# A change to a kernel

A Trainium2 kernel in raw Bass. Each change is traced through the code before it is run; then its result is given, and at the end why.

## The inputs

From the reference program:

~~~python
kernel_name = 'mk_lm_tower_d1_tok_ids1024_r4_90a37d'
~~~

The reference program's inputs, by name, type and shape:

~~~text
x: int32 [4, 2048]
L0_tok_weight: float32 [8000, 256]
L0_attn_Wd_q_w: float32 [256, 128]
L0_attn_Wd_q_b: float32 [128]
L0_attn_Wu_q_w: float32 [128, 256]
L0_attn_Wu_q_b: float32 [256]
L0_attn_Wq_r_w: float32 [128, 256]
L0_attn_Wq_r_b: float32 [256]
L0_attn_Wk_r_w: float32 [256, 256]
L0_attn_Wk_r_b: float32 [256]
L0_attn_Wd_kv_w: float32 [256, 128]
L0_attn_Wd_kv_b: float32 [128]
L0_attn_Wu_k_w: float32 [128, 256]
L0_attn_Wu_k_b: float32 [256]
L0_attn_Wu_v_w: float32 [128, 256]
L0_attn_Wu_v_b: float32 [256]
L0_attn_Wo_w: float32 [256, 256]
L0_attn_Wo_b: float32 [256]
L0_ffn_w_router: float32 [256, 32]
L0_ffn_w_gate: float32 [32, 256, 256]
L0_ffn_w_up: float32 [32, 256, 256]
L0_ffn_w_down: float32 [32, 256, 256]
~~~

## The kernel

This version passes the check below. Parts that the changes do not touch are left out, as marked.

~~~python
from contextlib import ExitStack
import numpy as np
import concourse.bass as bass
from concourse import mybir
F32 = mybir.dt.float32
F32R = mybir.dt.float32r
BF16 = mybir.dt.bfloat16
I32 = mybir.dt.int32
ACT = mybir.ActivationFunctionType
ALU = mybir.AluOpType
AX = mybir.AxisListType
P = 128
BATCH, SEQ, DM = 4, 2048, 256
T = BATCH * SEQ
HEADS, HD = 16, 16
# ... lines 16 to 19 left out
EPS = 1e-5
ROPE_BASE = 10000.0
SCALE = float(1.0 / np.sqrt(np.float32(HEADS + LATENT + LATENT)))
CH = 512
CT = CH // P
CPB = SEQ // CH
NCH = T // CH
KD = DM // P
PARTS = 3
# ... lines 29 to 32 left out
QUAD = 4
QUADS = BATCH * HEADS // QUAD
# ... lines 35 to 43 left out
    def sem(name):
        taken.append(nc.alloc_semaphore(name))
        return taken[-1]
    ctx.callback(clear)
    return sem
class FirstHeads:
    def __init__(self, nc, ctx, sem):
        def sb(name, shape, dt=F32):
            return ctx.enter_context(nc.sbuf_tensor(name, shape, dt, side="right"))
# ... lines 53 to 94 left out
class FirstStage:
    def __init__(self, sem):
        self.half_set = sem("half_set")
        self.trans_copied = sem("nt_ok")
        self.latents_copied = sem("lat_ok")
        self.values_copied = sem("val_ok")
        self.terms_ok = [sem("terms_ok_q"), sem("terms_ok_k")]
        self.full_ok = [sem("full_ok_q"), sem("full_ok_k")]
class RouterBuffers:
    NCONST = 6
    def __init__(self, nc, ctx, sem):
        def sb(name, shape, dt=F32):
            return ctx.enter_context(nc.sbuf_tensor(name, shape, dt))
        self.ctx = ctx
        self.ident = sb("ident_c", [P, P])
        self.tri_f = sb("tri_f", [P, P])
        self.earlier = sb("earlier", [P, P], BF16)
        self.all_ones = sb("all_ones", [P, P], BF16)
        self.w_o = sb("w_o", [P, KD, DM])
        self.w_router = sb("w_router", [P, KD, EXPERTS])
# ... lines 115 to 120 stand in the diff
        self.emb = sb("emb_c", [P, CPB, CT, DM])
        self.const_in = sem("const_in_c")
        self.att_in = [sem(f"att_in{i}") for i in range(CPB)]
        self.emb_in = [sem(f"emb_in{i}") for i in range(CPB)]
        self.emb_back = [sem(f"emb_back{i}") for i in range(CPB)]
        self.token_in = [sem(f"token_in{i}") for i in range(CPB)]
        self.bias_ok = sem("bias_ok")
    def load_const(self, sp, dram):
        for dst, src in ((self.ident, dram["ident"]), (self.tri_f, dram["tri"]), (self.b_o, dram["b_o"].to_broadcast([P, DM])),
                         (self.w_o, dram["w_o"].rearrange("(k p) n -> p k n", p=P)),
                         (self.w_router, dram["w_router"].rearrange("(k p) n -> p k n", p=P)),
                         (self.expert_no, dram["expert_no"].rearrange("p (t e) -> p t e", e=EXPERTS))):
            sp.dma_start(dst[:], src).then_inc(self.const_in, 16)
    def rows_of(self, dram, b, k):
        row = b * SEQ + k * CH
        return dram["emb"][bass.ds(row, CH)].rearrange("(t p) n -> p t n", p=P)
    def load_emb(self, sp, dram, b, k):
        sp.dma_start(self.emb[:, k], self.rows_of(dram, b, k)).then_inc(self.emb_in[k], 16)
    def store_emb(self, sp, dram, b, k):
        sp.dma_start(self.rows_of(dram, b, k), self.emb[:, k]).then_inc(self.emb_back[k], 16)
    def add_bias(self, pool, i):
# ... lines 142 to 144 left out
        pool.tensor_tensor(self.emb[:, k], self.emb[:, k], self.b_o[:].rearrange("p (a n) -> p a n", a=1).to_broadcast([P, CT, DM]),
                           ALU.add).then_inc(self.bias_ok, 1)
# ... lines 147 to 159 left out
def phase_a(nc, block, sem, dram, stage, first_heads):
    with ExitStack() as ctx:
        def sb(name, shape, dt=F32):
            return ctx.enter_context(nc.sbuf_tensor(name, shape, dt))
        cos_sb = sb("cos_sb", [P, SEQ])
        sin_sb = sb("sin_sb", [P, SEQ])
        ident = sb("ident_a", [P, P])
        w_down = sb("w_down_qkv", [P, 2, KD, LATENT])
        w_uq = sb("w_uq", [LATENT, DM])
        w_qr = sb("w_qr", [LATENT, DM])
        w_uk = sb("w_uk", [LATENT, DM])
        w_kr = sb("w_kr", [P, KD, DM])
        w_uv = sb("w_uv", [LATENT, DM])
        b_cols = sb("b_cols", [P, 10])
        b_v = sb("b_v", [P, DM])
        ids = sb("ids", [P, 4, CT], I32)
        emb = sb("emb", [P, 4, CT, DM])
        stats = sb("stats", [P, 4, CT, 6])
        mv = sb("mv", [P, 4, CT, 2])
        var_eps = sb("var_eps", [P, 4, CT])
        rstd = sb("rstd", [P, 4, CT])
        neg_half = sb("neg_half", [P, CT])
        neg_mean = sb("neg_mean", [P, 4, CT])
        shift = sb("shift", [P, 4, CT])
# ... lines 184 to 190 stand in the diff
        val = sb("val", [P, 2, CT, HEADS, VW])
        ps_t = ctx.enter_context(nc.psum_tensor("ps_t", [P, KD, CH], F32))
        ps_l = ctx.enter_context(nc.psum_tensor("ps_l", [P, 2, CH], F32))
        ps_r = ctx.enter_context(nc.psum_tensor("ps_r", [P, 4, CH], F32))
        ident_in = sem("ident_in_a")
        const_in = sem("const_in")
        tables_in = sem("tables_in")
        ids_in = [sem(f"ids_in{i}") for i in range(4)]
        rows_in = [sem(f"rows_in{i}") for i in range(4)]
        half_set = stage.half_set
        ones_set = sem("ones_set")
        stats_raw = sem("stats_raw")
        stats_ok = sem("stats_ok")
        eps_ok = sem("eps_ok")
        rstd_ok = sem("rstd_ok")
        shift_ok = sem("shift_ok")
        norm_ok = sem("norm_ok")
        trans_ok = sem("trans_ok")
        nt_ok = stage.trans_copied
# ... lines 210 to 215 left out
        terms_ok = stage.terms_ok
        sums_ok = [sem("sums_ok_q"), sem("sums_ok_k")]
        full_ok = stage.full_ok
        high_ok = [sem("high_ok_q"), sem("high_ok_k")]
        low_ok = [sem("low_ok_q"), sem("low_ok_k")]
# ... lines 221 to 225 left out
        def after(b, k, n=1):
            return b * (CPB * n) + (k + 1) * n
# ... lines 228 to 230 left out
        def _(sp):
# ... lines 232 to 237 left out
            for dst, src in ((b_cols, dram["b_cols"]), (w_qr, dram["w_qr"]), (w_uq, dram["w_uq"]),
                             (w_uv, dram["w_uv"]), (w_uk, dram["w_uk"]), (b_v, dram["b_v"].to_broadcast([P, DM]))):
                sp.dma_start(dst[:], src).then_inc(const_in, 16)
            sp.wait_ge(rows_in[0], 16 * CT)
            for dst, src in ((cos_sb, dram["cos"]), (sin_sb, dram["sin"])):
                sp.dma_start(dst[:], src).then_inc(tables_in, 16)
# ... lines 244 to 257 left out
            def chunk(b, k, last):
# ... lines 259 to 267 left out
                for t in range(CT):
                    dst = dram["vext"][bass.ds(b * QUAD, QUAD), k * CH + t * P:k * CH + (t + 1) * P, :]
                    sp.dma_start(dst.rearrange("q p n -> p q n"),
                                 val[:, par, t].rearrange("p (q j) n -> p q (j n)", q=QUAD)).then_inc(val_out[par], 16)
                for x in range(2):
                    sp.wait_ge(low_ok[x], after(b, k))
                    for g in range(HALVES):
                        for eo in range(2):
                            dst = dram["halves"][x][bass.ds(b * HEADS, HEADS), g, eo, :, k * CH:(k + 1) * CH]
                            sp.dma_start(dst, parts[:, par, x, g, eo, :]).then_inc(parts_out[par], 16)
            for b in range(BATCH):
                for k in range(CPB):
                    chunk(b, k, b == BATCH - 1)
                    first_loads(b, k)
            for par in range(2):
                sp.wait_ge(val_out[par], NCH // 2 * CT * 16)
                sp.wait_ge(parts_out[par], NCH // 2 * STORES * 16)
            for k in range(4):
                sp.wait_ge(emb_out[k], BATCH * 16)
        @block.gpsimd
        def _(pool):
            def gather(b, k):
                for t in range(CT):
                    pool.indirect_dma_start(
                        emb[:, k, t, :], None, dram["table"],
                        bass.IndirectOffsetOnAxis(ap=ids[:, k, t:t + 1], axis=0)).then_inc(rows_in[k], 16)
            def root(b, k):
                pool.wait_ge(eps_ok, after(b, k))
# ... lines 296 to 301 stand in the diff
                pool.wait_ge(ids_in[k], 16)
                gather(0, k)
            root(0, 0)
            root(0, 1)
            pool.wait_ge(ids_in[2], 16)
            gather(0, 2)
            first_heads.fill(pool)
            def chunk(b, k, last):
                ahead = None if last and k + 3 >= CPB else (b, k + 3) if k + 3 < CPB else (b + 1, k + 3 - CPB)
                if ahead:
# ... lines 312 to 333 stand in the diff
                pe.wait_ge(norm_ok, after(b, k, CT))
                pe.wait_ge(nt_ok, b * CPB + k)
                for t in range(CT):
                    for d in range(KD):
                        last = pe.transpose(ps_t[:, d, t * P:(t + 1) * P], normed[:, t, d * P:(d + 1) * P], ident[:])
                last.then_inc(trans_ok, 1)
            def latent(b, k):
                pe.wait_ge(nt_ok, after(b, k))
                for x in range(2):
                    for d in range(KD):
                        last = pe.matmul(ps_l[:, x, :], w_down[:, x, d, :], normed_t[:, k % 2, d, :],
                                         start=d == 0, stop=d == KD - 1)
# ... lines 346 to 352 stand in the diff
                for eo in range(2):
                    cols = slice(eo * P, (eo + 1) * P)
                    if x == 0:
                        last = pe.matmul(ps_r[:, eo, :], w_qr[:, cols], lat[:, k % 2, 0, :], start=True, stop=True)
                    else:
                        for d in range(KD):
                            last = pe.matmul(ps_r[:, eo, :], w_kr[:, d, cols], normed_t[:, k % 2, d, :],
                                             start=d == 0, stop=d == KD - 1)
                last.then_inc(rot_ps[x], 1)
            def content(b, k, x):
                pe.wait_ge(full_ok[1 - x], after(b, k, 2) if x else b * (CPB * 2) + k * 2)
                w = (w_uq, w_uk)[x]
                for eo in range(2):
                    last = pe.matmul(ps_r[:, 2 + eo, :], w[:, eo * P:(eo + 1) * P], lat[:, k % 2, x, :], start=True, stop=True)
                last.then_inc(cont_ps[x], 1)
            def values(b, k):
                for t in range(CT):
                    last = pe.matmul(ps_l[:, t // 2, (t % 2) * DM:(t % 2 + 1) * DM],
# ... lines 371 to 377 left out
            def chunk(b, k, last):
                more = not (last and k == CPB - 1)
                nxt = (b, k + 1) if k + 1 < CPB else (b + 1, 0)
                rotary(b, k, 0)
                early = more and (b, k) != (0, 0)
# ... lines 383 to 386 left out
                if more and not early:
                    transpose(*nxt)
                rotary(b, k, 1)
                if more:
# ... lines 391 to 393 left out
            for b in range(BATCH - 1):
                for k in range(CPB):
                    chunk(b, k, False)
            for k in range(CPB):
                chunk(BATCH - 1, k, True)
        @block.scalar
        def _(act):
# ... lines 401 to 403 left out
            def copy_lat(b, k):
                for x in range(2):
                    act.wait_ge(lat_ps, after(b, k, 2) - (1 - x))
                    act.activation(lat[:, k % 2, x, :], ps_l[:, x, :], ACT.Identity,
                                   bias=b_cols[:, x:x + 1]).then_inc(lat_ok, 1)
# ... lines 409 to 419 left out
            def split(b, k, x):
                act.wait_ge(full_ok[x], after(b, k, 2))
                act.wait_ge(parts_out[k % 2], uses(b, k, STORES * 16))
                act.activation(parts[:, k % 2, x, 0].bitcast(F32R), full[:, x], ACT.Copy).then_inc(high_ok[x], 1)
            def chunk(b, k, last):
                more = not (last and k == CPB - 1)
                nxt = (b, k + 1) if k + 1 < CPB else (b + 1, 0)
                if more:
# ... lines 428 to 431 left out
                if more:
# ... lines 433 to 435 left out
            for b in range(BATCH - 1):
                for k in range(CPB):
                    chunk(b, k, False)
            for k in range(CPB):
                chunk(BATCH - 1, k, True)
            split(BATCH - 1, CPB - 1, 1)
        @block.vector
        def _(dve):
            def row_stats(b, k):
                dve.wait_ge(rows_in[k], b * (16 * CT) + 16 * CT)
                for t in range(CT):
                    dve.bn_stats(stats[:, k, t, :], emb[:, k, t, :]).then_inc(stats_raw, 1)
            def row_moments(b, k):
                for t in range(CT):
                    dve.bn_aggr(mv[:, k, t, :], stats[:, k, t, :]).then_inc(stats_ok, 1)
            def root_inputs(b, k):
                dve.wait_ge(stats_ok, after(b, k, CT))
                dve.tensor_scalar(neg_mean[:, k, :], mv[:, k, :, 0], -1.0, None, ALU.mult)
                dve.tensor_scalar(var_eps[:, k, :], mv[:, k, :, 1], EPS, None, ALU.add).then_inc(eps_ok, 1)
            def rope_terms(b, k, x):
                pos = slice(k * CH, (k + 1) * CH)
# ... lines 457 to 465 stand in the diff
                dve.wait_ge(low_ok[x], b * CPB + k)
                for eo in range(2):
                    dve.scalar_tensor_tensor(full[:, x, eo, :], ps_r[:, 2 + eo, :], b_cols[:, 4 + 4 * x + eo:5 + 4 * x + eo],
                                             sums[:, x, eo, :], ALU.add, ALU.add).then_inc(full_ok[x], 1)
            dve.memset(val[:], 1.0).then_inc(ones_set, 1)
            for k in range(2):
                row_stats(0, k)
                dve.wait_ge(stats_raw, (k + 1) * CT)
                row_moments(0, k)
                root_inputs(0, k)
            dve.wait_ge(const_in, 16 * NCONST)
            dve.wait_ge(tables_in, 32)
# ... lines 478 to 483 stand in the diff
                    dve.tensor_tensor(val[:, k % 2, 2 * h:2 * h + 2, :, 0:HD],
# ... lines 485 to 500 stand in the diff
                for k in range(CPB):
                    chunk(b, k, False)
            for k in range(CPB):
                chunk(BATCH - 1, k, True)
def phase_b(nc, block, sem, dram, stage, first_heads, router, attention):
    UNITS = 2 * (SEQ // CH)
    KT = SEQ // P
    QT = CH // P
    KC = SEQ // 512
    GROUPS = UNITS * KT
    TILES = GROUPS * QUAD
    PER_UNIT = KT * QUAD
    HP = QUAD // 2
    MAXIMA = GROUPS * 2
    MAX_UNIT = HP * QT * KC
    STEPS = QUADS // 2
    LEAD = MAX_UNIT + 10
    LAG = 2
    BANKS = 3
    RING = 16
# ... lines 521 to 524 left out
    def places(last):
        order = []
        for n in range(TILES):
            lu, k, j = n // PER_UNIT, n // QUAD % KT, n % QUAD
            if k == TURN and j == 0 and not (last and lu == UNITS - 1):
                order.append(("turn", lu + 1))
            order.append(("tile", n))
        bank_of, uses_before, turn_before, turn_bank = {}, {}, {}, {}
        used, latest = [0] * BANKS, [None] * BANKS
        for place, (kind, i) in enumerate(order):
# ... lines 535 to 545 left out
    with ExitStack() as ctx, ExitStack() as within:
        def sb(name, shape, dt=F32):
            return router.ctx.enter_context(nc.sbuf_tensor(name, shape, dt))
        def inner(name, shape, dt=F32):
            return within.enter_context(nc.sbuf_tensor(name, shape, dt))
# ... lines 551 to 599 left out
        def _(sp):
# ... lines 601 to 605 left out
            def clear_slots(quad):
                n = SLOTS // QUADS
                dst = dram["slot_rows"][bass.ds(quad * n, n)].rearrange("(n p) r -> p n r", p=P)
                sp.dma_start(dst, empty[:].to_broadcast([P, n // P, ROW])).then_inc(slots_out, 16)
            def max_rows(step, lu):
                par, qt = (lu // 4) % 2, lu % 4
                sp.wait_ge(rows_ok, step * UNITS + lu + 1)
                for h in range(2):
                    row = BASE * h + SROWS
                    dst = queries[par][row:row + PARTS, qt].rearrange("r p (t q) -> r (p t) q", q=P)
                    sp.dma_start(dst, neg_rows[h * PARTS * HP * QT:(h + 1) * PARTS * HP * QT, lu % 2, :]).then_inc(rows_in[lu % 2], 16)
            def finish(step, lu):
# ... lines 618 to 628 left out
                dst = dram["att"][bass.ds((step * 2 + lu // 4) * QUAD, QUAD), :, (lu % 4) * CH:(lu % 4 + 1) * CH]
                sp.dma_start(dst.rearrange("a d t -> (a d) t"), heads_out[:, lu % 2, :]).then_inc(heads_out_done[lu % 2], 16)
# ... lines 631 to 634 left out
            router.load_const(sp, dram)
            def step_of(step, first, last):
                for lu in range(UNITS):
# ... lines 638 to 652 left out
                    b, k = BATCH - 1 - chunk // CPB, chunk % CPB
                    if lu % 4 == 0:
                        if chunk >= CPB:
                            sp.wait_ge(router.emb_back[k], 16 * (chunk // CPB))
                        router.load_emb(sp, dram, b, k)
                    if lu % 4 == 2:
                        clear_slots(step * 2 + q)
                    if lu % 4 == 3 and b > 0:
                        sp.wait_ge(router.bias_ok, chunk + 1)
                        router.store_emb(sp, dram, b, k)
                    if last and lu == 2:
                        for i in range(2):
                            sp.wait_ge(heads_out_done[i], CPB * UNITS // 4 * 16)
                        for k in range(CPB):
                            router.load_heads(sp, dram, 0, k)
                        for k in range(3):
                            router.load_tokens(sp, dram, 0, k)
# ... lines 670 to 675 left out
        def _(pool):
            pool.wait_ge(first_heads.ones_ok, 5)
            def split(step, lu):
                par, n = lu % 2, step * UNITS + lu + 1
                pool.wait_ge(neg_ok, n)
                pool.tensor_tensor(neg_split[:, par, :, 0], neg_max[:, par], zeros[:], ALU.add).then_inc(neg_1, 1)
                pool.wait_ge(neg_1, n)
                pool.tensor_tensor(neg_rest[:, par], neg_max[:, par], neg_split[:, par, :, 0], ALU.subtract).then_inc(neg_r1, 1)
                pool.wait_ge(neg_r1, n)
                pool.tensor_tensor(neg_split[:, par, :, 1], neg_rest[:, par], zeros[:], ALU.add).then_inc(neg_2, 1)
                pool.wait_ge(neg_2, n)
                pool.tensor_tensor(neg_split[:, par, :, 2], neg_rest[:, par], neg_split[:, par, :, 1], ALU.subtract).then_inc(split_ok, 1)
            def normalise(step, lu):
                pool.wait_ge(recip_in[lu % 2], step * (UNITS // 2 * 16) + (lu // 2) * 16 + 16)
                pool.wait_ge(heads_out_done[lu % 2], step * (UNITS // 2 * 16) + (lu // 2) * 16)
                pool.tensor_tensor(heads_out[:, lu % 2, :], weighted[:, lu % 2, :], recip_rows[:, lu % 2, :], ALU.mult).then_inc(heads_ok, 1)
            def step_of(step, first, last):
                for lu in range(UNITS):
# ... lines 694 to 697 left out
                    if lu % 4 == 1:
                        router.add_bias(pool, step * 2 + lu // 4)
# ... lines 700 to 704 left out
        def normalise_last(pool):
            pool.wait_ge(recip_in[1], STEPS * (UNITS // 2 * 16))
            pool.wait_ge(heads_out_done[1], STEPS * (UNITS // 2 * 16) - 16)
            pool.tensor_tensor(heads_out[:, 1, :], weighted[:, 1, :], recip_rows[:, 1, :], ALU.mult).then_inc(heads_ok, 1)
        attention.normalise_last = normalise_last
        @block.tensor
        def _(pe):
# ... lines 712 to 775 left out
            pe.wait_ge(stage.terms_ok[1], 4 * NCH)
# ... lines 777 to 783 left out
            def step_of(step, first, last):
                at = PLACES[1 if last else 0]
                behind = len(CATCH_UP) if first else 0
                for n in range(0, TILES, QUAD):
# ... lines 788 to 795 left out
                    more = not (last and n // 2 + LEAD >= MAXIMA)
                    for half in range(2):
                        i = n + 2 * half
                        m = i // 2 - behind
                        if turns and half == 0:
                            if more:
# ... lines 802 to 804 left out
                        else:
                            score(step, i, at, first)
                            if more:
                                maximum(step, m, 1)
                        if more:
# ... lines 810 to 893 left out
class ExpertWeights:
    def __init__(self, nc, ctx, sem):
        shape = [P, EXPERT_RING, 2 * KD, FF]
        self.gate = ctx.enter_context(nc.sbuf_tensor("w_gate", shape, F32, side="right"))
# ... lines 898 to 904 left out
        self.gate_up_in = [sem(f"gate_up_in{i}") for i in range(EXPERT_RING)]
        self.down_in = [sem(f"down_in{i}") for i in range(EXPERT_RING)]
    def load_rows(self, sp, dram, s, k):
        n = 2 * CAP
        src = dram["slot_rows"][bass.ds((s * EXPERT_RING + k) * n, n)].rearrange("(p b) r -> p b r", b=n // P)
        sp.dma_start(self.rows[:, k, :, 0:DM], src[:, :, 0:DM]).then_inc(self.normed_in[k], 16)
        sp.dma_start(self.rows[:, k, :, DM:ROW], src[:, :, DM:ROW]).then_inc(self.base_in[k], 16)
    def load(self, sp, dram, s, k):
        e = s * (2 * EXPERT_RING) + 2 * k
        for dst, name, done in ((self.gate, "w_gate", self.gate_up_in), (self.up, "w_up", self.gate_up_in), (self.down, "w_down", self.down_in)):
            src = dram[name][bass.ds(e, 2)].rearrange("e (d p) f -> p (e d) f", p=P)
            for h in range(2):
                sp.dma_start(dst[:, k, 2 * h:2 * h + 2], src[:, 2 * h:2 * h + 2]).then_inc(done[k], 16)
def phase_c(nc, block, sem, dram, out, stage, router, attention, experts):
    NCONST = router.NCONST
    FAR = float(1 << 20)
    with ExitStack() as ctx:
        def sb(name, shape, dt=F32):
# ... lines 923 to 929 stand in the diff
        mv = sb("mv_c", [P, 2, CT, 2])
        var_eps = sb("var_eps_c", [P, 2, CT])
        rstd = sb("rstd_c", [P, 2, CT])
        neg_mean = sb("neg_mean_c", [P, 2, CT])
        shift = sb("shift_c", [P, 2, CT])
        rows = sb("rows_c", [P, CPB, CT, ROW])
        rows_t = sb("rows_t", [P, 2, KD, CH])
        top = sb("top", [P, 2, CT])
        is_top = sb("is_top", [P, 2, CT, EXPERTS])
        below_top = sb("below_top", [P, 2, CT, EXPERTS])
        expd = sb("expd", [P, 2, CT, EXPERTS])
        marked = sb("marked", [P, 2, CT, EXPERTS])
        choice = sb("choice", [P, 2, CT])
        onehot = sb("onehot", [P, 2, CT, EXPERTS], BF16)
        exp_sum = sb("exp_sum", [P, 2, CT])
        places = sb("places", [P, 2, CT, EXPERTS])
        own_place = sb("own_place", [P, 2, CT, EXPERTS])
        place = sb("place", [P, 2, CT])
        over = sb("over", [P, 2, CT])
        slot_near = sb("slot_near", [P, 2, CT])
        slot = sb("slot", [P, CPB, CT], I32)
        ps_p = ctx.enter_context(nc.psum_tensor("ps_p", [P, 2, CH], F32))
        ps_t = ctx.enter_context(nc.psum_tensor("ps_tc", [P, KD, CH], F32))
        ps_l = ctx.enter_context(nc.psum_tensor("ps_lc", [P, CT, EXPERTS], F32))
        ps_c = ctx.enter_context(nc.psum_tensor("ps_c", [P, 16, EXPERTS], F32))
        const_in, att_in, emb_in = router.const_in, router.att_in, router.emb_in
        token_in, bias_ok = router.token_in, router.bias_ok
        cleared = sem("cleared")
        token_ok = sem("token_ok")
        half_set = stage.half_set
        masks_ok = sem("masks_ok")
        proj_ps = sem("proj_ps")
        resid_ok = sem("resid_ok")
# ... lines 963 to 968 stand in the diff
        base_ok = sem("base_ok")
        trans_ps = sem("trans_ps_c")
        trans_ok = sem("trans_ok_c")
        logits_ps = sem("logits_ps")
        below_ok = sem("below_ok")
        steps_ok = sem("steps_ok")
        TOP, IS_TOP, MARKED, CHOICE, SUM, PLACES, OWN, PLACE, OVER = range(1, 10)
        exp_ok = sem("exp_ok")
        onehot_ok = sem("onehot_ok")
        gate_ok = sem("gate_ok")
        count_ps = sem("count_ps")
        carry_set = sem("carry_set")
        carry_ok = sem("carry_ok")
        slot_ok = sem("slot_ok")
        scattered = [sem(f"scattered{i}") for i in range(CPB)]
        rows_out = [sem(f"rows_out{i}") for i in range(CPB)]
        def after(b, k, n=1):
            return b * (CPB * n) + (k + 1) * n
        def before(b, k, n=1):
# ... lines 988 to 990 left out
        def loops(chunk):
            for b in range(BATCH - 1):
                for k in range(CPB):
                    chunk(b, k, False)
            for k in range(CPB):
                chunk(BATCH - 1, k, True)
        @block.sync
        def _(sp):
            def chunk(b, k, last):
                if not last:
                    sp.wait_ge(resid_ok, after(b, k, 2))
                    sp.wait_ge(router.emb_back[k], 16 * (BATCH - 1))
                    router.load_emb(sp, dram, b + 1, k)
                    sp.wait_ge(proj_ps, after(b, k, 2))
                    if b + 1 == BATCH - 1 and k == 0:
                        for i in range(2):
                            sp.wait_ge(attention.heads_out_done[i], QUADS * (SEQ // CH) // 2 * 16)
                    router.load_heads(sp, dram, b + 1, k)
                row = b * SEQ + k * CH
                sp.wait_ge(base_ok, after(b, k))
                sp.dma_start(out[bass.ds(row, CH)].rearrange("(t p) n -> p t n", p=P), rows[:, k, :, DM:2 * DM]).then_inc(rows_out[k], 16)
                if not (last and k + 3 >= CPB):
                    if not (isinstance(b, int) and b == 0 and k == 0):
                        sp.wait_ge(token_ok, before(b, k))
                    router.load_tokens(sp, dram, *nxt(b, k, 3))
                if last and k < EXPERT_RING:
                    if k == 0:
                        sp.wait_ge(attention.slots_out, QUADS * 16)
                    experts.load(sp, dram, 0, k)
            loops(chunk)
            sp.dma_start(experts.ident[:], dram["ident"]).then_inc(experts.ident_in, 16)
            for k in range(CPB):
                sp.wait_ge(scattered[k], BATCH * CT * 16)
            experts.load_rows(sp, dram, 0, 0)
            for k in range(CPB):
                sp.wait_ge(rows_out[k], BATCH * 16)
# ... lines 1027 to 1038 stand in the diff
            attention.normalise_last(pool)
            root(0, 1)
            pool.wait_ge(attention.slots_out, QUADS * 16)
            def chunk(b, k, last):
                if not (last and k + 2 >= CPB):
                    root(*nxt(b, k, 2))
                pool.wait_ge(base_ok, after(b, k))
                pool.wait_ge(gate_ok, after(b, k))
                pool.wait_ge(token_ok, after(b, k))
                pool.wait_ge(slot_ok, after(b, k))
                for t in range(CT):
                    pool.indirect_dma_start(
                        dram["slot_rows"], bass.IndirectOffsetOnAxis(ap=slot[:, k, t:t + 1], axis=0),
                        rows[:, k, t, :], None, bounds_check=SLOTS - 1, oob_is_err=False).then_inc(scattered[k], 16)
            loops(chunk)
        @block.tensor
        def _(pe):
            def project(b, k, h):
                if h == 0:
# ... lines 1058 to 1100 left out
            def chunk(b, k, last):
                more = not (last and k == CPB - 1)
                if more:
                    transpose(*nxt(b, k))
                count(b, k)
                ahead = not (last and k + 3 >= CPB)
                if ahead:
                    project(*nxt(b, k, 3), 0)
                if more:
                    logits(*nxt(b, k))
                if ahead:
# ... lines 1112 to 1134 left out
            normalise(0, 1)
            loops(chunk)
        @block.vector
        def _(dve):
            def wide(ap):
                return ap.rearrange("p (t a) -> p t a", a=1).to_broadcast([P, CT, EXPERTS])
            def residual(b, k):
                if b == 0:
                    dve.wait_ge(bias_ok, (BATCH - 1) * CPB + k + 1)
                else:
                    dve.wait_ge(emb_in[k], 16 * (BATCH + b))
                for h in range(2):
                    dve.wait_ge(proj_ps, after(b, k, 2) - (1 - h))
                    dve.tensor_tensor(resid[:, k % 2, 2 * h:2 * h + 2, :], ps_p[:, h, :].rearrange("p (t n) -> p t n", t=2),
                                      emb[:, k, 2 * h:2 * h + 2, :], ALU.add).then_inc(resid_ok, 1)
            def row_stats(b, k):
                dve.wait_ge(resid_ok, after(b, k, 2))
                for t in range(CT):
                    dve.bn_stats(stats[:, t, :], resid[:, k % 2, t, :]).then_inc(stats_raw, 1)
# ... lines 1154 to 1163 stand in the diff
            def top_logit(b, k):
                dve.wait_ge(logits_ps, after(b, k))
                dve.tensor_reduce(top[:, k % 2], ps_l[:], AX.X, ALU.max).then_inc(steps_ok, 1)
            def compare(b, k):
                dve.wait_ge(steps_ok, before(b, k, OVER) + TOP)
                dve.tensor_tensor(is_top[:, k % 2], ps_l[:], wide(top[:, k % 2]), ALU.is_equal).then_inc(steps_ok, 1)
                dve.tensor_tensor(below_top[:, k % 2], ps_l[:], wide(top[:, k % 2]), ALU.subtract).then_inc(below_ok, 1)
            def mark(b, k):
                dve.wait_ge(steps_ok, before(b, k, OVER) + IS_TOP)
                dve.scalar_tensor_tensor(marked[:, k % 2], is_top[:, k % 2], -4.0 * EXPERTS, expert_no[:], ALU.mult, ALU.add).then_inc(steps_ok, 1)
            def choose(b, k):
                dve.wait_ge(steps_ok, before(b, k, OVER) + MARKED)
                dve.tensor_reduce(choice[:, k % 2], marked[:, k % 2], AX.X, ALU.min).then_inc(steps_ok, 1)
            def one_hot(b, k):
                dve.wait_ge(steps_ok, before(b, k, OVER) + CHOICE)
                dve.tensor_tensor(onehot[:, k % 2], marked[:, k % 2], wide(choice[:, k % 2]), ALU.is_equal).then_inc(onehot_ok, 1)
            def gate(b, k):
                dve.wait_ge(exp_ok, after(b, k))
                dve.tensor_reduce(exp_sum[:, k % 2], expd[:, k % 2], AX.X, ALU.add).then_inc(steps_ok, 1)
                dve.wait_ge(token_in[k], b * 16 + 16)
                dve.wait_ge(scattered[k], b * (16 * CT))
                dve.tensor_copy(rows[:, k, :, TOKEN_COL], token_no[:, k]).then_inc(token_ok, 1)
                dve.wait_ge(steps_ok, before(b, k, OVER) + SUM)
                dve.reciprocal(rows[:, k, :, GATE_COL:GATE_COL + 1], exp_sum[:, k % 2].rearrange("p (t a) -> p t a", a=1)).then_inc(gate_ok, 1)
            def counts(b, k):
                dve.wait_ge(count_ps, after(b, k))
                old = carry[:, k % 2, :].rearrange("p (a e) -> p a e", a=1).to_broadcast([P, CT, EXPERTS])
                dve.tensor_tensor(places[:, k % 2], ps_c[:, 0:CT, :], old, ALU.add).then_inc(steps_ok, 1)
                dve.tensor_tensor(carry[:, 1 - k % 2, :], ps_c[:, CT, :], carry[:, k % 2, :], ALU.add).then_inc(carry_ok, 1)
            def own(b, k):
                dve.wait_ge(steps_ok, before(b, k, OVER) + PLACES)
                dve.tensor_tensor(own_place[:, k % 2], places[:, k % 2], onehot[:, k % 2], ALU.mult).then_inc(steps_ok, 1)
            def slots(b, k):
                dve.wait_ge(steps_ok, before(b, k, OVER) + OWN)
                dve.tensor_reduce(place[:, k % 2], own_place[:, k % 2], AX.X, ALU.add).then_inc(steps_ok, 1)
                dve.wait_ge(steps_ok, before(b, k, OVER) + PLACE)
                dve.scalar_tensor_tensor(slot_near[:, k % 2], choice[:, k % 2], float(CAP), place[:, k % 2], ALU.mult, ALU.add)
                dve.tensor_scalar(over[:, k % 2], place[:, k % 2], float(CAP), FAR, ALU.is_ge, ALU.mult).then_inc(steps_ok, 1)
                dve.wait_ge(steps_ok, before(b, k, OVER) + OVER)
                dve.wait_ge(scattered[k], b * (16 * CT))
                dve.scalar_tensor_tensor(slot[:, k], slot_near[:, k % 2], 5.0 * EXPERTS * CAP, over[:, k % 2], ALU.add, ALU.add).then_inc(slot_ok, 1)
            dve.memset(all_ones[:], 1.0).then_inc(masks_ok, 1)
            dve.memset(carry[:], 0.0).then_inc(carry_set, 1)
            dve.wait_ge(const_in, 16 * NCONST)
            dve.tensor_copy(earlier[:], tri_f[:]).then_inc(masks_ok, 1)
            for k in range(2):
                residual(0, k)
# ... lines 1211 to 1217 stand in the diff
            def chunk(b, k, last):
                more = not (last and k + 2 >= CPB)
                n = nxt(b, k, 2)
                top_logit(b, k)
                compare(b, k)
                mark(b, k)
                choose(b, k)
                one_hot(b, k)
                if more:
# ... lines 1227 to 1237 stand in the diff
                if not (last and k == CPB - 1):
                    base(*nxt(b, k))
            loops(chunk)
def phase_d(nc, dram, out, experts):
    PAIRS_E = EXPERTS // 2
    RING = EXPERT_RING
    STEPS = PAIRS_E // RING
    PS = 2 * CAP
    NB = PS // P
    HALF = P // 2
    assert PS % P == 0
    with ExitStack() as ctx:
        def sb(name, shape, dt=F32):
            return ctx.enter_context(nc.sbuf_tensor(name, shape, dt))
        sem = semaphores(nc, ctx)
        ident, rows = experts.ident, experts.rows
        w_gate, w_up, w_down = experts.gate, experts.up, experts.down
        tokens = sb("tokens_d", [P, RING, NB], I32)
# ... lines 1256 to 1276 left out
        def after(s, k, n=1):
            return s * (RING * n) + (k + 1) * n
        def before(s, k, n=1):
# ... lines 1280 to 1286 left out
        with nc.Block(no_gpsimd_drain=True) as block:
# ... lines 1288 to 1315 left out
            def _(pe):
# ... lines 1317 to 1347 left out
                def pair(s, k, last):
# ... lines 1349 to 1352 left out
                    more = not (last and k == RING - 1)
                    if more:
                        transpose(*nxt(s, k), range(NB - 1))
                    pe.wait_ge(down_in[k], s * 32 + 32)
                    for i in range(NB):
                        down(s, k, i)
                        if i == 0 and more:
# ... lines 1360 to 1382 left out
            def _(dve):
# ... lines 1384 to 1387 left out
                def multiply(s, k, e):
                    for m in range(2):
                        dve.wait_ge(silu_ok, s * (4 * RING) + 4 * k + 2 * e + m + 1)
                        dve.wait_ge(up_ps, s * (4 * RING) + 4 * k + 2 * e + m + 1)
                        dve.tensor_tensor(hidden[:, k % 2, e, m, :], ps_u[m][:, 0:CAP], silu[:, e, m, :], ALU.mult).then_inc(hidden_ok, 1)
                def add(s, k, i):
                    n = NB * k + i
                    dve.wait_ge(down_ps, s * (RING * NB) + n + 1)
                    dve.scalar_tensor_tensor(result[:, k % 2, i, :], ps_y[n % 2][:, 0:DM], rows[:, k, i, GATE_COL:GATE_COL + 1],
                                             rows[:, k, i, DM:2 * DM], ALU.mult, ALU.add).then_inc(result_ok[n % 2], 1)
                def pair(s, k, last):
# ... lines 1399 to 1401 left out
                    for i in range(NB):
                        add(s, k, i)
                loops(pair)
def build(nc, dram, out, phases="ABCD"):
    dram["slot_rows"] = nc.dram_tensor("slot_rows", (SLOTS, ROW), F32, kind="Internal").ap()
    dram["halves"] = [nc.dram_tensor(f"halves_{x}", (BATCH * HEADS, HALVES, 2, HD // 2, SEQ), F32, kind="Internal").ap() for x in "qk"]
    with ExitStack() as experts_ctx:
        experts_sem = semaphores(nc, experts_ctx)
        with ExitStack() as whole:
            sem = semaphores(nc, whole)
            stage, attention = FirstStage(sem), Attention(sem)
            with nc.Block(no_gpsimd_drain=True) as block:
                with ExitStack() as heads_ctx:
# ... lines 1415 to 1417 left out
                    router = RouterBuffers(nc, router_ctx, sem)
                    phase_b(nc, block, sem, dram, stage, first_heads, router, attention)
                experts = ExpertWeights(nc, experts_ctx, experts_sem)
                with router_ctx:
                    phase_c(nc, block, sem, dram, out, stage, router, attention, experts)
# ... lines 1423 to 1429 left out
def laid_out(inputs):
# ... lines 1431 to 1438 left out
    out = {
# ... lines 1440 to 1443 left out
        "b_cols": np.stack(cols, axis=1), "b_v": a("Wu_v_b")[None], "b_o": a("Wo_b")[None],
# ... lines 1445 to 1449 left out
def program(nc, arrays, phases="ABCD"):
# ... lines 1451 to 1454 left out
    dram["qk"] = [nc.dram_tensor(f"split_{x}", (BATCH * HEADS, PARTS, 2, HD // 2, SEQ), BF16, kind="Internal").ap() for x in "qk"]
    dram["vext"] = nc.dram_tensor("vext", (QUADS, SEQ, QUAD * VW), F32, kind="Internal").ap()
    dram["emb"] = nc.dram_tensor("emb_rows", (T, DM), F32, kind="Internal").ap()
    dram["att"] = nc.dram_tensor("att", (BATCH * HEADS, VW, SEQ), F32, kind="Internal").ap()
# ... lines 1459 to 1464 left out
def kernel(**inputs):
# ... lines 1466 to 1471 left out
    return r.results[0]["out"].reshape(BATCH, SEQ, DM)
~~~

## The check

Each version is built for the chip and then run in the instruction-level simulator with its race detector on. The run must end, and the outputs must be finite and agree with the reference within bounds. A version can fail by a data race, a semaphore race, a deadlock, NaN or inf, wrong values, a read of memory that it has not written, or a refusal by the build. The simulator fills memory that was never written with NaN and refuses most reads of bytes that still belong to an earlier tile. The race detector takes semaphore waits and drains, with what follows from them, as order. Queue order serves between TensorE's matmuls and transposes, except in the row-tile case below; on another engine it does not order a compute instruction's write after an earlier compute instruction's read, whatever the distance. It also counts as data races, when nothing orders them, two engines on one PSUM bank and 32-partition quadrant, reads included; two matmuls from different row tiles of one tiling mode into one bank and quadrant; and two Pool instructions in which different Q7 cores both read or both write the same 16 partitions, the cores being counted from each operand's start partition. A wait on an engine's compute instruction covers its earlier compute instructions. Most reads of SBUF or PSUM bytes last written under another tensor's name are refused, padding included.

## Change 1, to the kernel above

~~~diff
--- before.py
+++ after.py
@@ -115,6 +115,8 @@
         self.b_o = sb("b_o", [P, DM])
         self.expert_no = sb("expert_no", [P, CT, EXPERTS])
         self.neg_half = sb("neg_half_c", [P, CT])
+        self.eps_sb = sb("eps_c", [P, CT])
+        self.no_mean = sb("no_mean_c", [P, CT])
         self.carry = sb("carry", [P, 2, EXPERTS])
         self.token_no = sb("token_no", [P, CPB, CT], I32)
         self.att_t = sb("att_t", [P, CPB, KD, CH])
@@ -184,7 +186,8 @@
         normed = sb("normed", [P, CT, DM])
         normed_t = sb("normed_t", [P, 2, KD, CH])
         lat = sb("lat", [P, 2, 2, CH])
-        terms = sb("terms", [P, 2, 4, CH])
+        terms = sb("terms", [P, 1, 4, CH])
+        terms_k = sb("terms_k", [P, 2, CH])
         sums = sb("sums", [P, 2, 2, CH])
         full = sb("full", [P, 2, 2, CH])
         parts = sb("parts", [P, 2, 2, HALVES, 2, CH])
@@ -296,6 +299,9 @@
                 pool.tensor_tensor(rstd[:, k, :], var_eps[:, k, :], neg_half[:], ALU.pow).then_inc(rstd_ok, 1)
                 pool.wait_ge(rstd_ok, after(b, k))
                 pool.tensor_tensor(shift[:, k, :], neg_mean[:, k, :], rstd[:, k, :], ALU.mult).then_inc(shift_ok, 1)
+            def rest(b, k, x):
+                pool.wait_ge(high_ok[x], after(b, k))
+                pool.tensor_tensor(parts[:, k % 2, x, 1].bitcast(F32R), full[:, x], parts[:, k % 2, x, 0], ALU.subtract).then_inc(low_ok[x], 1)
             pool.memset(neg_half[:], -0.5).then_inc(half_set, 1)
             pool.wait_ge(half_set, 1)
             for k in range(2):
@@ -312,22 +318,22 @@
                     pool.wait_ge(norm_ok, b * (CPB * CT) + k * CT)
                     pool.wait_ge(emb_out[ahead[1]], ahead[0] * 16)
                     pool.wait_ge(ids_in[ahead[1]], ahead[0] * 16 + 16)
+                    gather(*ahead)
                 pool.wait_ge(terms_ok[0], after(b, k, 4))
                 pool.wait_ge(full_ok[0], b * (CPB * 2) + k * 2)
                 pool.tensor_tensor(sums[:, 0, 0, :], terms[:, 0, 0, :], terms[:, 0, 1, :], ALU.subtract).then_inc(sums_ok[0], 1)
                 pool.tensor_tensor(sums[:, 0, 1, :], terms[:, 0, 2, :], terms[:, 0, 3, :], ALU.add).then_inc(sums_ok[0], 1)
-                if ahead:
-                    gather(*ahead)
                 if not (last and k + 2 >= CPB):
                     root(*((b, k + 2) if k + 2 < CPB else (b + 1, k + 2 - CPB)))
-                for x in range(2):
-                    pool.wait_ge(high_ok[x], after(b, k))
-                    pool.tensor_tensor(parts[:, k % 2, x, 1].bitcast(F32R), full[:, x], parts[:, k % 2, x, 0], ALU.subtract).then_inc(low_ok[x], 1)
+                if (b, k) != (0, 0):
+                    rest(*((b, k - 1) if k else (b - 1, CPB - 1)), 1)
+                rest(b, k, 0)
             for b in range(BATCH - 1):
                 for k in range(CPB):
                     chunk(b, k, False)
             for k in range(CPB):
                 chunk(BATCH - 1, k, True)
+            rest(BATCH - 1, CPB - 1, 1)
         @block.tensor
         def _(pe):
             def transpose(b, k):
@@ -346,7 +352,7 @@
                     last.then_inc(lat_ps, 1)
             def rotary(b, k, x):
                 if x == 0:
-                    pe.wait_ge(terms_ok[1], b * (CPB * 4) + k * 4)
+                    pe.wait_ge(sums_ok[1], b * (CPB * 2) + k * 2)
                     pe.wait_ge(lat_ok, after(b, k, 2))
                 else:
                     pe.wait_ge(terms_ok[0], after(b, k, 4))
@@ -457,9 +463,18 @@
                 dve.wait_ge(rot_ps[x], after(b, k))
                 if x == 0:
                     dve.wait_ge(sums_ok[0], b * (CPB * 2) + k * 2)
-                for n, (eo, tab) in enumerate(((0, cos_sb), (1, sin_sb), (1, cos_sb), (0, sin_sb))):
-                    dve.scalar_tensor_tensor(terms[:, x, n, :], ps_r[:, eo, :], b_cols[:, 2 + 4 * x + eo:3 + 4 * x + eo],
+                    dsts = [terms[:, 0, n, :] for n in range(4)]
+                else:
+                    dsts = [terms_k[:, 0, :], ps_r[:, 0, :], terms_k[:, 1, :], ps_r[:, 1, :]]
+                order = ((0, cos_sb), (1, sin_sb), (1, cos_sb), (0, sin_sb)) if x == 0 else \
+                        ((0, cos_sb), (0, sin_sb), (1, cos_sb), (1, sin_sb))
+                for dst, (eo, tab) in zip(dsts, order):
+                    dve.scalar_tensor_tensor(dst, ps_r[:, eo, :], b_cols[:, 2 + 4 * x + eo:3 + 4 * x + eo],
                                              tab[:, pos], ALU.add, ALU.mult).then_inc(terms_ok[x], 1)
+            def key_sums(b, k):
+                dve.wait_ge(terms_ok[1], after(b, k, 4))
+                dve.tensor_tensor(sums[:, 1, 0, :], terms_k[:, 0, :], ps_r[:, 1, :], ALU.subtract).then_inc(sums_ok[1], 1)
+                dve.tensor_tensor(sums[:, 1, 1, :], terms_k[:, 1, :], ps_r[:, 0, :], ALU.add).then_inc(sums_ok[1], 1)
             def add_content(b, k, x):
                 dve.wait_ge(cont_ps[x], after(b, k))
                 dve.wait_ge(sums_ok[x], after(b, k, 2))
@@ -478,6 +493,13 @@
             dve.wait_ge(ones_set, 1)
             def chunk(b, k, last):
                 rope_terms(b, k, 0)
+                ahead = None if last and k + 2 >= CPB else (b, k + 2) if k + 2 < CPB else (b + 1, k + 2 - CPB)
+                if (b, k) == (0, 0):
+                    row_stats(*ahead)
+                if ahead:
+                    dve.wait_ge(stats_raw, after(*ahead, CT))
+                    row_moments(*ahead)
+                    root_inputs(*ahead)
                 dve.wait_ge(val_out[k % 2], uses(b, k, CT * 16))
                 for h in range(2):
                     dve.wait_ge(val_ps, after(b, k, 2) - (1 - h))
@@ -485,16 +507,11 @@
                                       ps_l[:, h, :].rearrange("p (t h d) -> p t h d", t=2, d=HD),
                                       bv_twice, ALU.add).then_inc(val_ok, 1)
                 add_content(b, k, 0)
-                ahead = None if last and k + 2 >= CPB else (b, k + 2) if k + 2 < CPB else (b + 1, k + 2 - CPB)
-                if ahead:
-                    row_stats(*ahead)
-                    dve.wait_ge(stats_raw, after(*ahead, CT))
-                    row_moments(*ahead)
-                    root_inputs(*ahead)
                 rope_terms(b, k, 1)
-                dve.wait_ge(terms_ok[1], after(b, k, 4))
-                dve.tensor_tensor(sums[:, 1, 0, :], terms[:, 1, 0, :], terms[:, 1, 1, :], ALU.subtract).then_inc(sums_ok[1], 1)
-                dve.tensor_tensor(sums[:, 1, 1, :], terms[:, 1, 2, :], terms[:, 1, 3, :], ALU.add).then_inc(sums_ok[1], 1)
+                key_sums(b, k)
+                third = None if last and k + 3 >= CPB else (b, k + 3) if k + 3 < CPB else (b + 1, k + 3 - CPB)
+                if third:
+                    row_stats(*third)
                 add_content(b, k, 1)
             bv_twice = b_v[:].rearrange("p (a h d) -> p a h d", a=1, d=HD).to_broadcast([P, 2, HEADS, HD])
             for b in range(BATCH - 1):
@@ -923,7 +940,7 @@
             return ctx.enter_context(nc.sbuf_tensor(name, shape, dt))
         ident, tri_f, earlier, all_ones = router.ident, router.tri_f, router.earlier, router.all_ones
         w_o, w_router, expert_no = router.w_o, router.w_router, router.expert_no
-        neg_half, carry = router.neg_half, router.carry
+        neg_half, eps_sb, no_mean, carry = router.neg_half, router.eps_sb, router.no_mean, router.carry
         token_no, att_t, emb = router.token_no, router.att_t, router.emb
         resid = sb("resid", [P, 2, CT, DM])
         stats = sb("stats_c", [P, CT, 6])
@@ -963,6 +980,7 @@
         stats_raw = sem("stats_raw_c")
         stats_ok = sem("stats_ok_c")
         eps_ok = sem("eps_ok_c")
+        neg_mean_ok = sem("neg_mean_ok_c")
         rstd_ok = sem("rstd_ok_c")
         shift_ok = sem("shift_ok_c")
         norm_ok = sem("norm_ok_c")
@@ -1027,12 +1045,18 @@
         @block.gpsimd
         def _(pool):
             def root(b, k):
+                pool.wait_ge(stats_ok, after(b, k, CT))
+                pool.tensor_tensor(var_eps[:, k % 2, :], mv[:, k % 2, :, 1], eps_sb[:], ALU.add).then_inc(eps_ok, 1)
+                pool.tensor_tensor(neg_mean[:, k % 2, :], no_mean[:], mv[:, k % 2, :, 0], ALU.subtract).then_inc(neg_mean_ok, 1)
                 pool.wait_ge(eps_ok, after(b, k))
                 pool.tensor_tensor(rstd[:, k % 2, :], var_eps[:, k % 2, :], neg_half[:], ALU.pow).then_inc(rstd_ok, 1)
                 pool.wait_ge(rstd_ok, after(b, k))
+                pool.wait_ge(neg_mean_ok, after(b, k))
                 pool.tensor_tensor(shift[:, k % 2, :], neg_mean[:, k % 2, :], rstd[:, k % 2, :], ALU.mult).then_inc(shift_ok, 1)
             pool.memset(neg_half[:], -0.5).then_inc(half_set, 1)
-            pool.wait_ge(half_set, 2)
+            pool.memset(eps_sb[:], EPS).then_inc(half_set, 1)
+            pool.memset(no_mean[:], 0.0).then_inc(half_set, 1)
+            pool.wait_ge(half_set, 6)
             pool.wait_ge(proj_ps, 1)
             pool.memset(rows[:, :, :, 2 * DM:ROW], 0.0).then_inc(cleared, 1)
             root(0, 0)
@@ -1154,10 +1178,6 @@
             def row_moments(b, k):
                 for t in range(CT):
                     dve.bn_aggr(mv[:, k % 2, t, :], stats[:, t, :]).then_inc(stats_ok, 1)
-            def root_inputs(b, k):
-                dve.wait_ge(stats_ok, after(b, k, CT))
-                dve.tensor_scalar(neg_mean[:, k % 2, :], mv[:, k % 2, :, 0], -1.0, None, ALU.mult)
-                dve.tensor_scalar(var_eps[:, k % 2, :], mv[:, k % 2, :, 1], EPS, None, ALU.add).then_inc(eps_ok, 1)
             def base(b, k):
                 dve.wait_ge(norm_ok, after(b, k, CT))
                 dve.tensor_tensor(rows[:, k, :, DM:2 * DM], resid[:, k % 2], rows[:, k, :, 0:DM], ALU.add).then_inc(base_ok, 1)
@@ -1211,7 +1231,6 @@
                 row_stats(0, k)
                 dve.wait_ge(stats_raw, (k + 1) * CT)
                 row_moments(0, k)
-                root_inputs(0, k)
             base(0, 0)
             dve.wait_ge(carry_set, 1)
             dve.wait_ge(cleared, 1)
@@ -1227,11 +1246,9 @@
                     residual(*n)
                     row_stats(*n)
                     dve.wait_ge(stats_raw, after(*n, CT))
+                gate(b, k)
                 if more:
                     row_moments(*n)
-                gate(b, k)
-                if more:
-                    root_inputs(*n)
                 counts(b, k)
                 own(b, k)
                 slots(b, k)
~~~

### Trace

1. The diff in order, without judgement.
 - RouterBuffers: adds `eps_sb` and `no_mean`, each [P, CT] fp32.
 - Phase A buffers: `terms` shrinks to [P,1,4,CH]; `terms_k` [P,2,CH] is new.
 - Phase A Pool: a `rest` helper. The gather moves before the query sums. The key remainder of chunk k-1 runs in chunk k, with a last `rest` after the loop.
 - Phase A PE: `rotary` x=0 waits `sums_ok[1]` instead of `terms_ok[1]`.
 - Phase A DVE: key terms go to `terms_k[:, 0]`, `ps_r[:, 0]`, `terms_k[:, 1]`, `ps_r[:, 1]`. `key_sums` is new. Row statistics move to three chunks ahead, moments to after the query terms.
 - Phase C: aliases, `neg_mean_ok`. Pool `root` computes `var_eps` and `neg_mean`. Three memsets on `half_set`, wait 6. DVE `root_inputs` and its calls go; `gate` precedes `row_moments`.

2. Space. `eps_sb` and `no_mean` take 16 bytes each per partition before padding. `terms` goes from 2*4*512*4 = 16384 bytes to 8192, and `terms_k` adds 4096, so phase A shrinks by 4096 bytes. The router's growth is small; the total cannot be formed from the printed lines.

3. Pool in phase A. Does the delayed `rest(…, 1)` read `full[:, 1]` before it is overwritten? Key `add_content` of the next chunk has `dve.wait_ge(low_ok[x], b * CPB + k)`, and at (0,1) that is 1, raised by `rest(0,0,1)`. Pool runs that in chunk (0,1) after the query sums, which need only `terms_ok[0]` and `full_ok[0]` at 2, so it does not wait on key content of its own chunk. The last remainder (3,3) is run after the loop, so `low_ok[1]` reaches 16 and the SP's last wait is met. This closes.

4. Gather placement. It still follows `norm_ok`, `emb_out` and `ids_in`; only Pool work after it moved. `row_stats` three ahead waits `rows_in[k]` at 16*CT per batch. At (0,0), `row_stats(0,2)` runs first and waits for the gather that Pool issued before its loop; `row_stats(0,3)` at the end of (0,0) waits for the gather issued in Pool chunk (0,0), whose own waits are on `norm_ok`, at 0, and loads. `stats_raw` then counts 12 at (0,2) and 16 at (0,3), as `after(*ahead, CT)` asks. The statistics go to `stats[:, k]`, a slot for each k. Closed.

5. PE `rotary` x=0 overwrites `ps_r[:, 0]` and `ps_r[:, 1]`. `key_sums` now reads those banks, so the wait has to cover it. At chunk (0,1) the wait is `sums_ok[1] >= 2`, raised by both key sums of (0,0). At (0,0) it is 0. The PE overwrite is ordered after the reads.

6. Operand rules for the new key terms. `scalar_tensor_tensor(dst, ps_r[:, eo, :], b_cols…, tab[:, pos], …)` has one PSUM tensor input and an SBUF table; an fp32 output into PSUM is allowed. `key_sums` has one SBUF and one PSUM input. The Trainium skill's PSUM page limits a VectorE instruction to one PSUM tensor input, and both forms keep to it. Values: `ps_r[:, 0]` holds even*sin and `ps_r[:, 1]` odd*sin, so even*cos - odd*sin and odd*cos + even*sin come out as before.

7. Is the in-place write ordered against the preceding read? For x=1 the pairs run as:
 - instruction 1: reads `ps_r[:, 0, :]`, writes `terms_k[:, 0, :]`, increments `terms_ok[1]`;
 - instruction 2: reads `ps_r[:, 0, :]`, writes `ps_r[:, 0, :]`;
 - instruction 3: reads `ps_r[:, 1, :]`, writes `terms_k[:, 1, :]`;
 - instruction 4: reads and writes `ps_r[:, 1, :]`.
 The loop body is one instruction with `.then_inc(terms_ok[x], 1)`; no wait stands between trips. The waits before the loop (`rot_ps[1]`) are met before instruction 1. The first wait on `terms_ok[1]` is in `key_sums`, after all four. So instruction 2 writes the 2 KiB bank that instruction 1 reads, with queue order alone between them, and likewise 4 after 3. The check states that on an engine other than TensorE queue order does not order a write after an earlier read. The old code wrote `terms[:, x, n, :]`, a different buffer, and had no such pair. This is a data race in the first chunk of phase A, and in every later chunk.

8. Phase C Pool count. `half_set` is raised once in phase A (`pool.memset(neg_half[:], -0.5).then_inc(half_set, 1)`) and now three times in phase C: 1 + 3 = 4. The wait is `pool.wait_ge(half_set, 6)`. Could an unprinted line supply two more? In the old code the wait of 2 had to cover the phase C memset of `neg_half` before the pow read it. Had earlier lines already raised the count past 1, that wait would have covered nothing. Hence 4 is what the printed lines give, and Pool stops at 6: `root(0, 0)` never runs, `shift_ok` and `norm_ok` follow, and DVE stops in `base(0, 0)`. This is a second fault, a hang in phase C.

9. Phase C DVE, for waits lost with `root_inputs`. The `stats` tile is reused; its old guard was the `stats_ok` wait. `row_stats` still waits `resid_ok`, raised by DVE's own residual adds issued after the earlier `bn_aggr`, so that wait covers it. `mv[:, k % 2]` is rewritten two chunks later, after `base` of that chunk has waited `norm_ok`, which follows Pool's root. No fault here.

10. New Pool reads in `root` of phase C: `mv` is guarded by `stats_ok` at `after(b, k, CT)`; `shift` is guarded by `neg_mean_ok`; `pow` by `eps_ok`. All are SBUF. These close, apart from the count of step 8.

11. Weighing. Step 7 is met in chunk (0,0) of phase A on every schedule; step 8 is met only at the start of phase C. The forecast is a data race between the consecutive VectorE key terms on `ps_r`, with the hang on `half_set` behind it; should the detector let the same-engine pair through, the hang would be the failure.

Verdict before the run: it fails with a data race (chance of passing: 3 in 100).

### Result

The version deadlocked.

~~~text
DeadlockException: Deadlock detected!
simulate(): machine quiescent with 6 timeline(s) still parked — deadlock:
  Core 0: PL is stuck at I-42748 (EventSemaphore, just before kernel.py:1061): half_set (Sem100) is 4 and must be >= 6. Everything found on this core that adds to it has run; PL I-42746 (Memset, kernel.py:1058) is the last in program order.
  Core 0: ACT is stuck at I-43884 (EventSemaphore, just before kernel.py:1148): shift_ok_c (Sem233) is 0 and must be >= 1. PL I-42757 (TensorTensor, kernel.py:1055) would add 1, but comes 6 instructions after I-42748, where PL is stuck; 15 more instructions would add to it.
  Core 0: DVE is stuck at I-44095 (TensorTensor, kernel.py:1183): norm_ok_c (Sem234) is 0 and must be >= 4. ACT I-43885 (Activation, kernel.py:1148) would add 1, but comes 1 instruction after I-43884, where ACT is stuck; 63 more instructions would add to it.
  Core 0: SP is stuck at I-3699 (DMACopy, kernel.py:647): heads_ok (Sem205) is 63 and must be >= 64. PL I-42760 (TensorTensor, kernel.py:725) would add 1, but comes 8 instructions after I-42748, where PL is stuck.
  Core 0: PE is stuck at I-43164 (EventSemaphore, just before kernel.py:1095): norm_ok_c (Sem234) is 0 and must be >= 4. ACT I-43885 (Activation, kernel.py:1148) would add 1, but comes 1 instruction after I-43884, where ACT is stuck; 63 more instructions would add to it.
~~~

## Trying a fix

Step 8 found it: PL is stuck on `half_set` at 4, needing 6; phase A adds one, phase C three. The other printed waits follow; five of six appear. A wait for 4 covers all memsets. Step 7's unordered `ps_r` pairs also need waits.

~~~diff
--- before.py
+++ after.py
@@ -469,5 +469,7 @@
                 order = ((0, cos_sb), (1, sin_sb), (1, cos_sb), (0, sin_sb)) if x == 0 else \
                         ((0, cos_sb), (0, sin_sb), (1, cos_sb), (1, sin_sb))
-                for dst, (eo, tab) in zip(dsts, order):
+                for n, (dst, (eo, tab)) in enumerate(zip(dsts, order)):
+                    if x == 1 and n % 2:
+                        dve.wait_ge(terms_ok[1], after(b, k, 4) - 4 + n)
                     dve.scalar_tensor_tensor(dst, ps_r[:, eo, :], b_cols[:, 2 + 4 * x + eo:3 + 4 * x + eo],
                                              tab[:, pos], ALU.add, ALU.mult).then_inc(terms_ok[x], 1)
@@ -1057,5 +1059,5 @@
             pool.memset(eps_sb[:], EPS).then_inc(half_set, 1)
             pool.memset(no_mean[:], 0.0).then_inc(half_set, 1)
-            pool.wait_ge(half_set, 6)
+            pool.wait_ge(half_set, 4)
             pool.wait_ge(proj_ps, 1)
             pool.memset(rows[:, :, :, 2 * DM:ROW], 0.0).then_inc(cleared, 1)
~~~

Four increments meet the wait for 4, so `root(0, 0)` starts with all three constants written. In each key chunk the waits count one and three finished terms, ordering both in-place writes after the preceding reads; their increments come earlier on VectorE, so neither can block. No buffer grows. The remaining risk is a race or wrong value in phases C and D, which the deadlock kept from running; the printed waits there appear to close. Chance of passing: 88 in 100.

The patched version passed the check.

The run confirms that the threshold of 4 cures the deadlock; the patched version was not run on a chip. The waits on `terms_ok[1]` add more order than a run showed necessary: the first run went through phase A's key terms and reported only the deadlock, so "also need waits" is unproven. The check's rule, as printed, asks for order on these pairs. "phases C and D, which the deadlock kept from running" is too wide: phase C had begun.

## Why change 1 failed

By the code, a wait for at least a count is met only if the increments that can precede it sum to at least that count. Before the change, one memset in each of phases A and C matched the old threshold, so the wait covered the constant that `root` reads. A chip would hang too: the Trainium skill's page on debugging hangs lists unsatisfiable semaphore waits as a cause.

The trace in hindsight. Step 8 found the fault. Step 7 declared a certain race on `ps_r`, which the run did not report, and step 11, with the verdict, went wrong by ranking it above the hang. The failing version ran those lines in phase A and reported a deadlock in phase C, with no race. The patched version orders the pairs with added waits, so its pass does not show that they needed them.

Step 11 did allow that the detector might let the pair through and named the hang as what would then follow. Step 8 rested on a sum that holds on every schedule; step 7 rested on applying the check's rule to an in-place pair. The sum deserved the greater weight.

To carry over. When a change alters the increments of a semaphore or the threshold of a wait on it, sum every increment that can precede the wait, earlier phases included, and compare with the threshold. An unreachable threshold is certain to hang if the run gets that far.
